# A change to a kernel

A Trainium2 kernel in raw Bass. Each change is traced through the code before it is run; then its result is given, and at the end why.

## The inputs

From the reference program:

~~~python
kernel_name = 'mk_xattn_ffn_d1_seqx_r4_51f25f'
~~~

The reference program's inputs, by name, type and shape:

~~~text
x: float32 [4, 512, 512]
itok_BxS_13_99985: int32 [4, 512]
ctx_2048: float32 [4, 512, 512]
L0_ffn_router_w: float32 [8, 512]
L0_ffn_wg: float32 [8, 512, 512]
L0_ffn_wu: float32 [8, 512, 512]
L0_ffn_wd: float32 [8, 512, 512]
~~~

## The kernel

This version passes the check below. Parts that the changes do not touch are left out, as marked.

~~~python
from contextlib import ExitStack
import concourse.bass as bass
from concourse import mybir
ALU = mybir.AluOpType
ACT = mybir.ActivationFunctionType
X = mybir.AxisListType.X
F32 = mybir.dt.float32
F32R = mybir.dt.float32r
BF16 = mybir.dt.bfloat16
F16 = mybir.dt.float16
I8 = mybir.dt.int8
I16 = mybir.dt.int16
I32 = mybir.dt.int32
U32 = mybir.dt.uint32
P = 128
N = 2048
D = 512
K = D // P
# ... lines 19 to 25 stand in the diff
QMAX = 127.0
CAP = N + P
FILLER_BLOCK = E2 * CAP
SCRATCH_ROWS = FILLER_BLOCK + P
ROW = D + 8
RSTD, INV, SCALE, NEG, TOKEN, CUBE, RATIO = range(D, D + 7)
BEYOND = 1.0e9
# ... lines 33 to 39 stand in the diff
WIDTH = D + 2 * E2
CR_TICK = FOLD - 1
SOLO = range(FOLD + 4, 16)
# ... lines 43 to 49 stand in the diff
assert len(ORDER) == TICKS + ABOVE
X_MATRIX = 19
X_USERS = range(RING - 1, B1, RING)
SUM_PIECES = 4
EXTRA_CUTS = (0, 704, 1376, 2048)
# ... lines 55 to 61 left out
def moe_program(nc, x_in, tokens_in, ctx_in, ctx_rows_in, router_in, weights_in, out):
    with ExitStack() as whole:
        stack = [whole]
        def sb(name, shape, dt):
            return stack[-1].enter_context(nc.sbuf_tensor(name, shape, dt))
        def sem(name):
            return whole.enter_context(nc.semaphore(name))
        x1_rows = nc.dram_tensor("x1_rows", [SCRATCH_ROWS, ROW], F32).ap()
        banks = whole.enter_context(nc.psum_tensor("banks", [P, 8 * D], F32))
# ... lines 71 to 87 stand in the diff
        ones16 = sb("ones16", [P, P], BF16)
# ... lines 89 to 95 stand in the diff
        token1_i = sb("token1_i", [P, TILES], I32)
        token_ids = sb("token_ids", [P, TILES], I32)
        at_least = sb("at_least", [P, (E1 + 1) * TILES], F32)
        member = sb("member", [P, E1 * TILES], F32)
        scan = sb("scan", [P, E1 * TILES], F32)
        earlier = sb("earlier", [P, E1 * TILES], F32)
        placed = sb("placed", [P, E1 * TILES], F32)
        place = sb("place", [P, TILES], F32)
# ... lines 104 to 109 left out
        gather1 = sb("gather1", [P, B1], I32)
        expert1_f = sb("expert1_f", [P, B1], F32)
# ... lines 112 to 119 stand in the diff
        w_scale = sb("w_scale", [P, MATS], F32)
# ... lines 121 to 134 left out
        early_full = sb("early_full", [P, E2], I32)
        expert_block = sb("expert_block", [P, E2], F32)
# ... lines 137 to 148 stand in the diff
        expert2 = [sb(f"expert2_{i}", [P, 1], I32) for i in range(2)]
        run_last = sb("run_last", [P, RUNS], F32)
# ... lines 151 to 160 stand in the diff
        fac = [sb(f"fac{i}", [P, 3], F32) for i in range(2)]
        with ExitStack() as inner:
            stack.append(inner)
            h = sb("h", [P, D], F32)
# ... lines 165 to 170 stand in the diff
        relu, relu2 = sb("relu", [P, D], F32), sb("relu2", [P, D], F32)
# ... lines 172 to 178 stand in the diff
        row_hot = spare(12, TILES * P, F16).rearrange("p (t r) -> p t r", t=TILES)
        block_hot = spare(13, TILES * B1, F16).rearrange("p (t b) -> p t b", t=TILES)
        ones_wide = spare(14, 2 * E1 * TILES, F32)
# ... lines 182 to 198 left out
        def cols_of(slots, col, n=1):
            if slots[0] < EARLY:
                tile, first = staged[slots[0] // 3], slots[0] % 3
            else:
                tile, first = late_rows, slots[0] - EARLY
            if len(slots) == 1:
                return tile[:, first * ROW + col:first * ROW + col + n]
            three = tile[:, first * ROW:(first + len(slots)) * ROW].rearrange("p (s c) -> p s c", c=ROW)
            return three[:, :, col:col + n]
# ... lines 208 to 216 left out
        counts_ps, mean_ps, logits_ps = bank[6][:, 0:E2], bank[6], bank[7]
        tT_ps = bank[0][:, 0:D // 4].bitcast(BF16)
        g_ps, u_ps = [bank[4], bank[3]], [bank[1], bank[2]]
# ... lines 220 to 226 stand in the diff
            return halves.rearrange("p (c t two) -> p c two t", two=2, t=P)[:, k // 2, k % 2, :]
        def down_bank(b):
            return {B2 - 2: u_ps[1], B2 - 1: g_ps[1]}.get(b, d_ps[b % 2])
        made, token_in, router_landed = sem("made"), sem("token_in"), sem("router_landed")
        iota_read, part_made = sem("iota_read"), sem("part_made")
        consts_ready = sem("consts_ready")
        ctx_in_sem = [sem(f"ctx_in{e}") for e in range(E1)]
# ... lines 234 to 245 left out
        dve_part, act_part, cut_ready = sem("dve_part"), sem("act_part"), sem("cut_ready")
# ... lines 247 to 255 left out
        y_ready, x1_ready, mean2_ready, norm2 = (sem(n) for n in ("y_ready", "x1_ready", "mean2_ready", "norm2"))
        squares_ready, largest_ready = sem("squares_ready"), sem("largest_ready")
# ... lines 258 to 266 left out
        filler_out, masked_ready, late_token_ready = (sem(n) for n in ("filler_out", "masked_ready", "late_token_ready"))
# ... lines 268 to 273 stand in the diff
        prod_ready, amax_ready, inv_ready, r_scale_ready, out_scale_ready = (
            sem(n) for n in ("prod_ready", "amax_ready", "inv_ready", "r_scale_ready", "out_scale_ready"))
        r8_ready, rT_ps_ready, rT_ready = (sem(n) for n in ("r8_ready", "rT_ps_ready", "rT_ready"))
        d_ready, out_ready, out_done = sem("d_ready"), sem("out_ready"), sem("out_done")
# ... lines 278 to 280 left out
        def group_of(s):
            return next(i for i, slots in enumerate(GROUPS) if s in slots)
        def shared(i):
            return sum(j not in SOLO for j in range(i + 1))
# ... lines 285 to 290 stand in the diff
        @block.sync
        def _(sp):
            sp.dma_start(token_ids[:, :], tokens_in).then_inc(token_in, 16)
            sp.dma_start(router[:, :], router_in).then_inc(router_landed, 16)
            def load_context(e):
                sp.dma_start(ctx_raw[e], ctx_in[e]).then_inc(ctx_in_sem[e], 16)
            def load_weights(i):
                if i in (2, 3):
                    sp.dma_start(staged_of(i), weights_in[ORDER[i]]).then_inc(staged_early_in[i - 2], 16)
                    return
                if i >= 4:
                    last = i - 4 if i < 6 else i - 2
# ... lines 303 to 317 left out
            for i in range(4, len(ORDER)):
# ... lines 319 to 326 left out
                if i == 8:
                    heads = x1_rows[0:FILLER_BLOCK].rearrange("(e c) w -> c e w", c=CAP)
                    sp.dma_start(heads[0:P], filler[:, None, :].to_broadcast([P, E2, ROW])).then_inc(filler_out, 16)
                if i == FIRST_PIECE[0] + ABOVE + 1:
                    sp.wait_ge(ctx_lo_ready, E1)
                    sp.dma_start(extra, weights_in[EXTRA[0]]).then_inc(extra_in, 16)
                    load_rows(3)
                if i == FIRST_PIECE[1] + ABOVE + 1:
# ... lines 335 to 342 stand in the diff
            for s in range(EARLY):
                if s % 3 == 0:
                    sp.wait_ge(dve_part, shared(len(ORDER) - 2 + s // 3))
                    sp.wait_ge(act_part, len(ORDER) - 1 + s // 3)
                load(s)
            sp.wait_ge(slots_ready, 2)
            for b in range(B1 - ROWS, B1):
# ... lines 350 to 357 stand in the diff
            pool.reg_mov(last_token, N - 1)
            pool.reg_mov(last_place, SCRATCH_ROWS - 1)
            pool.iota(iota_i[:, :], [[1, P]], base=0, channel_multiplier=0).then_inc(made, 1)
            pool.iota(token1_i[:, :], [[P, TILES]], base=1, channel_multiplier=1).then_inc(made, 1)
            pool.memset(ones_wide, 1.0).then_inc(made, 1)
            pool.memset(before[:, :], 0.0).then_inc(made, 1)
            pool.memset(ones[:, :], 1.0).then_inc(made, 1)
            pool.wait_ge(made, 4)
# ... lines 366 to 368 left out
            pool.wait_ge(made, 7)
            pool.affine_select(ident[:, :], ident[:, :], [[-1, P]], ALU.not_equal, 1.0, base=0,
                               channel_multiplier=1).then_inc(made, 1)
            pool.wait_ge(iota_read, 1)
            pool.memset(part_of_block, 1.0 / P).then_inc(part_made, 1)
            pool.memset(half_powers[:, :], -0.5).then_inc(made, 1)
            pool.memset(minus_one[:, :], -1.0).then_inc(made, 1)
            pool.memset(expert_step[:, :], 1.0).then_inc(made, 1)
# ... lines 377 to 394 stand in the diff
                if not 0 <= b < B1:
                    return
                if b == RING - 1:
                    pool.wait_ge(ctx_lo_ready, 2)
                if b >= RING:
                    pool.wait_ge(x1_ready, b - RING + 1)
# ... lines 401 to 468 left out
            def place(b):
# ... lines 470 to 513 left out
            def factors_of(group):
# ... lines 515 to 524 stand in the diff
                if late:
                    which = slice(slots[0] - EARLY, slots[-1] + 1 - EARLY)
                    pool.tensor_scalar(step[:, which, None], cols_of(slots, RATIO), 1.0, 1.0 / QMAX, ALU.max,
                                       ALU.mult).then_inc(sizes, 1)
                    pool.wait_ge(sizes, done + 1)
                    pool.tensor_tensor(cube[:, which], step[:, which], step[:, which], ALU.mult).then_inc(sizes, 1)
                    pool.wait_ge(sizes, done + 2)
                    pool.tensor_tensor(cube[:, which], cube[:, which], step[:, which], ALU.mult).then_inc(sizes, 1)
                    done += 3
                    pool.wait_ge(sizes, done)
                    cubes = cube[:, which, None]
                pool.tensor_tensor(cap_scale[:, few, None], cubes, gu, ALU.mult).then_inc(sizes, 1)
                pool.tensor_tensor(down_size[:, few, None], cubes, gud, ALU.mult).then_inc(sizes, 1)
# ... lines 538 to 544 stand in the diff
                    pool.tensor_tensor(late_token[:, which, None], cols_of(slots, TOKEN).bitcast(I32),
                                       masked[:, which, None], ALU.add).then_inc(late_token_ready, 1)
# ... lines 547 to 588 left out
        def _(act):
# ... lines 590 to 808 left out
        def _(dve):
# ... lines 810 to 841 left out
            wide = [P, E1, TILES]
# ... lines 843 to 852 left out
            wide = [P, TILES, B1]
# ... lines 854 to 858 left out
            for first, end in HOT_TILES:
                wide = [P, end - first, P]
# ... lines 861 to 870 left out
            wide = [P, B1, E1 - 1]
# ... lines 872 to 877 left out
            dve.tensor_scalar(valid[:, :], table_ps, 0.0, None, ALU.is_gt).then_inc(table_read, 1)
            dve.wait_ge(made, 8)
            dve.tensor_copy(ident16[:, :], ident[:, :])
# ... lines 881 to 887 stand in the diff
                              ALU.add).then_inc(consts_ready, 1)
# ... lines 889 to 891 left out
            dve.tensor_tensor(router3, router3, router_sum[:, None, :].to_broadcast([P, K, E2]),
                              ALU.subtract).then_inc(centred, 1)
            def low_half(e, part):
# ... lines 895 to 897 left out
                ins = dve.tensor_tensor(whole_chunks(ctx_lo, e)[:, two],
# ... lines 899 to 902 left out
            def sides_of_router():
                wide = [P, E1, K, E2]
# ... lines 905 to 1070 left out
            def next_link(ins):
                count[0] += 1
# ... lines 1073 to 1123 stand in the diff
                next_link(dve.tensor_scalar(early_full[:, :], counts_ps, 1.0 / P, 0.5 / P - 0.5, ALU.mult, ALU.add))
                after_links()
                dve.sem_inc(counts_read, 1)
                dve.tensor_tensor(early_delta[:, 1:E2], expert_block[:, 1:], early_full[:, 0:E2 - 1], ALU.subtract)
# ... lines 1128 to 1168 stand in the diff
                next_link(dve.tensor_tensor(gu, gate_mean, gate_mean, ALU.mult))
                yield
                after_links()
                next_link(dve.scalar_tensor_tensor(gu, gu, EPS * EPS, up_mean, ALU.mult, ALU.mult))
                yield
# ... lines 1174 to 1184 stand in the diff
                    dve.wait_ge(hT_ready, B1)
                dve.tensor_scalar(t8[b % 2][:, :], cols_of([b], 0, D), cols_of([b], NEG), cols_of([b], SCALE),
                                  ALU.add, ALU.mult).then_inc(t8_ready, 1)
            def product_of(b):
                if not 0 <= b < B2:
                    return
                dve.wait_ge(u_ready, b + 1)
# ... lines 1192 to 1225 left out
            def first_factors():
                slots = list(GROUPS[0])
                few = slice(slots[0], slots[-1] + 1)
                gu, gud = (by_slot[0][:, i * EARLY:i * EARLY + len(slots), None] for i in (0, 1))
# ... lines 1230 to 1288 left out
            for t in range(2, TICKS):
# ... lines 1290 to 1348 left out
                if t in EXTRA_TOTAL:
# ... lines 1350 to 1355 stand in the diff
                    cut(t + ABOVE)
# ... lines 1357 to 1381 left out
            quantise(3)
# ... lines 1383 to 1389 stand in the diff
            quantise(4)
            next(late)
# ... lines 1392 to 1415 left out
        def _(pe):
# ... lines 1417 to 1425 left out
            def table_part(first, end):
                for t in range(first, end):
                    last = pe.matmul(bank[6][:, 0:B1], row_hot[:, t, :], block_hot[:, t, :],
                                     start=(t == 0), stop=(t == TILES - 1))
                return last
            for i, (first, end) in enumerate(HOT_TILES):
                pe.wait_ge(hot_ready, i + 1)
                last = table_part(first, end)
# ... lines 1434 to 1439 left out
            def transpose1(ps, src):
                for k in range(K):
                    last = pe.transpose(ps[:, k * P:(k + 1) * P], src[:, k * P:(k + 1) * P], ident[:, :])
# ... lines 1443 to 1537 left out
            def second_product(b):
# ... lines 1539 to 1543 left out
                if b == B1 - 2:
                    def ahead(n):
                        if n == 2:
                            transpose_p(B1 - 1)
                if b == B1 - 1:
                    pe.wait_ge(pT_hi_ready, B1)
                    def ahead(n):
# ... lines 1551 to 1569 left out
            def logits(b):
# ... lines 1571 to 1579 left out
                for k in range(K):
                    last = pe.matmul(logits_ps[:, 0:E2], x1T[:, k * P:(k + 1) * P],
# ... lines 1582 to 1599 left out
            def transpose2(ps, src):
                for c in range(K // 2):
# ... lines 1602 to 1614 stand in the diff
                if not 0 <= b < B2:
# ... lines 1616 to 1630 stand in the diff
                pe.wait_ge(t8_ready, b + 1)
# ... lines 1632 to 1638 left out
            def gate_product(b):
# ... lines 1640 to 1644 left out
                if b == 0:
                    pe.wait_ge(cut_ready, MATS - 1)
# ... lines 1647 to 1653 stand in the diff
                if b >= 2:
                    pe.wait_ge(prod_ready, b - 1)
                if b == 0:
# ... lines 1657 to 1663 stand in the diff
                pe.wait_ge(r8_ready, b + 1)
# ... lines 1665 to 1669 left out
            def transpose_last(half):
                pe.wait_ge(r8_ready, B2 + half)
# ... lines 1672 to 1677 left out
            def down_product(b):
# ... lines 1679 to 1690 left out
                ahead = None
# ... lines 1692 to 1698 stand in the diff
                              start=True, stop=True)
# ... lines 1700 to 1816 left out
~~~

## The check

Each version is built for the chip and then run in the instruction-level simulator with its race detector on. The run must end, and the outputs must be finite and agree with the reference within bounds. A version can fail by a data race, a semaphore race, a deadlock, NaN or inf, wrong values, a read of memory that it has not written, or a refusal by the build. The simulator fills memory that was never written with NaN and refuses most reads of bytes that still belong to an earlier tile.

## Change 1, to the kernel above

~~~diff
--- before.py
+++ after.py
@@ -19,7 +19,11 @@
 TILES = N // P
 E1, E2 = 4, 8
 B1 = TILES + E1 - 1
-B2 = TILES + E2 - 1
+HALF = P // 2
+SPLITS = E2 // 2
+SPLIT = TILES
+B2 = SPLIT + SPLITS
+assert 2 * B2 >= (N + E2 * (HALF - 1)) // HALF
 MATS = 3 * E2
 ID_STEP = 25000 // E1
 EPS = 1e-5
@@ -33,7 +37,7 @@
 MASKED = 1 << 20
 EARLY, EARLY_AFTER = 5, 14
 FULL = 9
-RUNS = 2 * E2 + 1
+RUNS = 2 * (E2 + 1)
 DVE_COLS = 512
 FOLD = 5
 LEFT, RIGHT = E2, E2 + D
@@ -43,7 +47,11 @@
 RING, ROWS = 5, 3
 WARM_UP = (9, 3)
 TICKS, STEPS = B1 + 1, B2 + 5
-GROUPS = [range(0, 3), range(3, EARLY), range(EARLY, FULL), range(9, 11), range(11, 15), range(15, 19), range(19, B2)]
+GROUPS = [range(0, 3), range(3, EARLY), range(EARLY, FULL), range(9, 11), range(11, 15), range(15, 18), range(18, B2)]
+LATE = B2 - EARLY
+SECOND, PLACE0 = 32, 2
+SPLIT_PLACE = 2 * (SPLIT - EARLY) + PLACE0
+FAR = 1 << 17
 EXTRA = (21, 22)
 ORDER = [m for m in range(MATS) if m not in EXTRA]
 ABOVE = 2
@@ -71,17 +79,9 @@
         bank = [banks[:, i * D:(i + 1) * D] for i in range(8)]
         ternary = sb("ternary", [P, MATS * K * D], BF16)
         staged = [sb(f"staged{i}", [P, K * D], F32) for i in range(2)]
-        x = [sb(f"x{i}", [P, D], F32) for i in range(RING - 1)]
-        x = [tile[:, :] for tile in x]
-        hT_hi = sb("hT_hi", [P, D], F32R)
-        p = sb("p", [P, D], F32)
-        pT_hi, pT_lo = sb("pT_hi", [P, D], F32R), sb("pT_lo", [P, D], F32R)
         row = [sb(f"row{i}", [P, ROW], F32) for i in range(ROWS)]
-        squares = sb("squares", [P, D], F32)
-        filler = sb("filler", [P, ROW], F32)
         ident = sb("ident", [P, P], F32)
         ident16 = sb("ident16", [P, P], BF16)
-        before = sb("before", [P, P], F32)
         before16 = sb("before16", [P, P], BF16)
         from16 = sb("from16", [P, P], BF16)
         ones = sb("ones", [P, P], F32)
@@ -89,7 +89,6 @@
         iota_i = sb("iota_i", [P, P], I32)
         part_of_block = iota_i[:, :].bitcast(F32)
         iota = sb("iota", [P, P], F32)
-        iota16 = sb("iota16", [P, P], F16)
         half_powers = sb("half_powers", [P, 2], F32)
         minus_one = sb("minus_one", [P, B2], F32)
         token1 = sb("token1", [P, TILES], F32)
@@ -112,8 +111,6 @@
         expert1 = sb("expert1", [P, B1], I32)
         router = sb("router", [P, K * E2], F32)
         router_sum = sb("router_sum", [P, E2], F32)
-        abs_sum = sb("abs_sum", [P, 2 * len(ORDER)], F32)
-        dump = sb("dump", [P, K * D // SUM_PIECES], BF16)
         extra_sum = sb("extra_sum", [P, 2 * SUM_PIECES], F32)
         fence = sb("fence", [P, 8], F32)
         w_mean = sb("w_mean", [P, MATS], F32)
@@ -137,12 +134,18 @@
         early_first = sb("early_first", [P, E2 + 1], F32)
         early_capped = sb("early_capped", [P, E2 + 1], F32)
         early_left = sb("early_left", [P, E2], F32)
-        taken_full_ends = sb("taken_full_ends", [P, 3 * E2], I32)
+        early_taken = sb("early_taken", [P, E2], F32)
+        half_end, pair_end = sb("half_end", [P, E2], I32), sb("pair_end", [P, E2], I32)
         late_first = sb("late_first", [P, RUNS], F32)
-        early_reached, late_reached = sb("early_reached", [P, E2 + 2], F32), sb("late_reached", [P, RUNS + 2], F32)
-        early_delta, late_delta = sb("early_delta", [P, E2 + 2], F32), sb("late_delta", [P, RUNS + 2], F32)
-        expert_step = sb("expert_step", [P, RUNS], F32)
-        in_run = [sb(f"in_run{i}", [P, RUNS], F32) for i in range(2)]
+        early_reached, late_reached = sb("early_reached", [P, E2 + 2], F32), sb("late_reached", [P, RUNS + 1], F32)
+        early_delta = sb("early_delta", [P, E2 + 2], F32)
+        expert_step = sb("expert_step", [P, E2], F32)
+        run_halves, run_floor = sb("run_halves", [P, RUNS - 1], F32), sb("run_floor", [P, RUNS - 1], F32)
+        run_start, run_shift = sb("run_start", [P, RUNS], F32), sb("run_shift", [P, RUNS + 1], F32)
+        run_expert = sb("run_expert", [P, RUNS], F32)
+        half_place, reach, half_row = (sb(n, [P, 1], F32) for n in ("half_place", "reach", "half_row"))
+        reach_parts = sb("reach_parts", [P, 3], F32)
+        in_run = [sb(f"in_run{i}", [P, RUNS + 1], F32) for i in range(2)]
         picked = [sb(f"picked{i}", [P, RUNS + 2], F32) for i in range(2)]
         slot_block = [sb(f"slot_block{i}", [P, 2], F32) for i in range(2)]
         base = [sb(f"base{i}", [P, 1], I32) for i in range(2)]
@@ -151,10 +154,10 @@
         begins = sb("begins", [P, 1], F32)
         gu_mean, gud_mean = sb("gu_mean", [P, RUNS], F32), sb("gud_mean", [P, RUNS], F32)
         slot_means = [sb("slot_means0", [P, 2], F32), sb("slot_means1", [P, 3], F32)]
-        spread = scan[:, 0:3 * (B2 - EARLY)]
-        by_slot = [member[:, 0:2 * EARLY], sb("by_slot1", [P, 3 * (B2 - EARLY)], F32)]
-        masked, late_token = earlier[:, 0:B2 - EARLY].bitcast(I32), sb("late_token", [P, B2 - EARLY], I32)
-        step, cube = placed[:, 0:B2 - EARLY], placed[:, 32:32 + B2 - EARLY]
+        spread = [scan[:, 0:2 * EARLY], iota_i[:, 0:2 * 3 * LATE].bitcast(F32)]
+        by_slot = [member[:, 0:2 * EARLY], sb("by_slot1", [P, 3 * LATE], F32)]
+        masked, late_token = earlier[:, 0:LATE].bitcast(I32), sb("late_token", [P, LATE], I32)
+        step, cube = placed[:, 0:LATE], placed[:, 32:32 + LATE]
         cap_scale, down_size = sb("cap_scale", [P, B2], F32), sb("down_size", [P, B2], F32)
         least_max = sb("least_max", [P, B2], F32)
         out_scale = sb("out_scale", [P, B2], F32)
@@ -165,6 +168,17 @@
             hT_lo = sb("hT_lo", [P, D], F32R)
             ctx_hi = sb("ctx_hi", [P, E1 * K * WIDTH], F32R)
             ctx_lo = sb("ctx_lo", [P, E1 * K * WIDTH], F32R)
+            x = [sb(f"x{i}", [P, D], F32) for i in range(RING - 1)]
+            x = [tile[:, :] for tile in x]
+            hT_hi = sb("hT_hi", [P, D], F32R)
+            p = sb("p", [P, D], F32)
+            pT_hi, pT_lo = sb("pT_hi", [P, D], F32R), sb("pT_lo", [P, D], F32R)
+            squares = sb("squares", [P, D], F32)
+            filler = sb("filler", [P, ROW], F32)
+            dump = sb("dump", [P, K * D // SUM_PIECES], BF16)
+            before = sb("before", [P, P], F32)
+            iota16 = sb("iota16", [P, P], F16)
+            abs_sum = sb("abs_sum", [P, 2 * len(ORDER)], F32)
             stack.pop()
         t8 = [sb(f"t8_{i}", [P, D], I8) for i in range(2)]
         qT = [sb(f"qT{i}", [P, D], BF16) for i in range(2)]
@@ -172,7 +186,8 @@
         prod = [sb(f"prod{i}", [P, D], F32) for i in range(2)]
         r8 = sb("r8", [P, D], I8)
         rT = [sb(f"rT{i}", [P, D], BF16) for i in range(2)]
-        late_rows = sb("late_rows", [P, (B2 - EARLY) * ROW], F32)
+        late_rows = sb("late_rows", [P, LATE * ROW], F32)
+        twin = [sb(f"twin{i}", [P, 3 * K * D], BF16) for i in range(SPLITS)]
         def spare(matrix, n, dt):
             first = matrix * K * D
             return ternary[:, first:first + n].bitcast(dt)
@@ -220,7 +235,11 @@
         rT_ps, d_ps = bank[7][:, 0:D // 4].bitcast(BF16), [bank[5], bank[6]]
         last_ps = [rT_ps[:, 0:P], tT_ps[:, 0:P]]
         router_ps = bank[4][:, 0:E2]
-        by_slot_ps = [bank[7][:, 256:256 + 2 * EARLY], bank[0][:, 256:256 + 3 * (B2 - EARLY)]]
+        by_slot_ps = [bank[7][:, 256:256 + 2 * EARLY], bank[0][:, 256:256 + 3 * LATE]]
+        def of_experts(table):
+            return table[:, 0:RUNS].rearrange("p (r e) -> p r e", r=2)[:, :, 0:E2]
+        def left_over(table):
+            return table[:, 0:RUNS].rearrange("p (r e) -> p r e", r=2)[:, :, E2:]
         def pairs(transposed):
             return transposed.bitcast(I8)
         def side(halves, k):
@@ -268,6 +287,8 @@
         slots_ready, experts2_ready, blocks_ready = (sem(n) for n in ("slots_ready", "experts2_ready", "blocks_ready"))
         spread_ready, by_slot_ready = sem("spread_ready"), sem("by_slot_ready")
         x1_in = [sem(f"x1_in{s}") for s in range(B2)]
+        twin_in = [sem(f"twin_in{i}") for i in range(SPLITS)]
+        halves_made = sem("halves_made")
         first_sizes, sizes = sem("first_sizes"), sem("sizes")
         t8_ready, tT_ready, qT_ready = (sem(n) for n in ("t8_ready", "tT_ready", "qT_ready"))
         g_ready, u_ready, relu_ready, relu2_ready = (sem(n) for n in ("g_ready", "u_ready", "relu_ready", "relu2_ready"))
@@ -285,6 +306,8 @@
         def sizes_of(group):
             early = group_of(EARLY) - 1
             return 3 * min(group, early) + 6 * max(group - early, 0)
+        def rows_of(s):
+            return 16 if s < SPLIT else 32
         def norm2_at(b):
             return 7 * min(b, EARLY_AFTER + 1) + 5 * max(b - EARLY_AFTER - 1, 0)
         block = whole.enter_context(nc.Block())
@@ -335,8 +358,19 @@
                     sp.wait_ge(extra_part, SCALE_PIECES)
                     sp.dma_start(extra, weights_in[EXTRA[1]]).then_inc(extra_in, 16)
             def load(s):
-                first = sp.value_load(base[s >= EARLY][s:s + 1, 0:1], min_val=0, max_val=SCRATCH_ROWS - P)
+                place = s if s < EARLY else s - EARLY
+                first = sp.value_load(base[s >= EARLY][place:place + 1, 0:1], min_val=0, max_val=SCRATCH_ROWS - P)
                 sp.dma_start(cols_of([s], 0, ROW), x1_rows[bass.ds(first, P)]).then_inc(x1_in[s], 16)
+            def load_half(s, half):
+                place = s - EARLY + half * SECOND
+                first = sp.value_load(base[1][place:place + 1, 0:1], min_val=0, max_val=SCRATCH_ROWS - HALF)
+                sp.dma_start(cols_of([s], 0, ROW)[half * HALF:(half + 1) * HALF],
+                             x1_rows[bass.ds(first, HALF)]).then_inc(x1_in[s], 16)
+            def copy_matrices(s):
+                place = s - EARLY + SECOND
+                e = sp.value_load(expert2[1][place:place + 1, 0:1], min_val=0, max_val=E2 - 1)
+                sp.dma_start(twin[s - SPLIT][:, :], ternary[:, bass.ds(e * (3 * K * D), 3 * K * D)])\
+                    .then_inc(twin_in[s - SPLIT], 16)
             sp.wait_ge(slots_ready, 1)
             for b in range(EARLY_AFTER - ROWS + 1, EARLY_AFTER + 1):
                 sp.wait_ge(row_out[b % ROWS], landed(b))
@@ -350,8 +384,16 @@
                 sp.wait_ge(row_out[b % ROWS], landed(b))
             sp.wait_ge(y_ready, B1)
             sp.wait_ge(filler_out, 32)
-            for s in range(EARLY, B2):
+            for s in range(EARLY, SPLIT):
                 load(s)
+            sp.wait_ge(experts2_ready, 2)
+            sp.wait_ge(cut_ready, MATS)
+            sp.wait_ge(x1_ready, B1)
+            sp.wait_ge(largest_ready, B1)
+            for s in range(SPLIT, B2):
+                for half in range(2):
+                    load_half(s, half)
+                copy_matrices(s)
         @block.gpsimd
         def _(pool):
             last_token, last_place = pool.alloc_register("last_token"), pool.alloc_register("last_place")
@@ -377,18 +419,21 @@
             pool.memset(filler[:, :], 1.0).then_inc(made, 1)
             pool.wait_ge(made, 11)
             pool.memset(expert_step[:, 0:1], 0.0).then_inc(made, 1)
-            pool.memset(expert_step[:, E2:E2 + 1], 1.0 - E2).then_inc(made, 1)
-            pool.memset(expert_step[:, 2 * E2:], 0.0).then_inc(made, 1)
             pool.memset(early_first[:, 0:1], 0.0).then_inc(made, 1)
-            pool.memset(late_first[:, 0:1], float(EARLY)).then_inc(made, 1)
-            for runs, reached, delta in ((E2, early_reached, early_delta), (RUNS, late_reached, late_delta)):
-                pool.memset(reached[:, runs:runs + 1], 0.0).then_inc(made, 1)
-                pool.memset(delta[:, runs:runs + 1], 0.0).then_inc(made, 1)
-                pool.memset(delta[:, runs + 1:], 1.0).then_inc(made, 1)
+            pool.memset(early_reached[:, E2:E2 + 1], 0.0).then_inc(made, 1)
             pool.memset(early_delta[:, 0:1], 0.0).then_inc(made, 1)
-            pool.memset(gu_mean[:, 2 * E2:], 1.0).then_inc(made, 1)
-            pool.memset(run_last[:, 2 * E2:], float(FILLER_BLOCK)).then_inc(made, 1)
-            pool.memset(gud_mean[:, 2 * E2:], 1.0).then_inc(made, 1)
+            pool.memset(early_delta[:, E2:E2 + 1], 0.0).then_inc(made, 1)
+            pool.memset(early_delta[:, E2 + 1:], 1.0).then_inc(made, 1)
+            pool.memset(late_first[:, 0:1], float(PLACE0)).then_inc(made, 1)
+            pool.memset(late_reached[:, RUNS:], 0.0).then_inc(made, 1)
+            pool.memset(run_shift[:, RUNS:], 1.0).then_inc(made, 1)
+            pool.memset(run_halves[:, E2:E2 + 1], 0.0).then_inc(made, 1)
+            pool.memset(run_floor[:, 0:E2], 0.0).then_inc(made, 1)
+            pool.memset(run_floor[:, E2:E2 + 1], float(SPLIT_PLACE)).then_inc(made, 1)
+            pool.memset(run_floor[:, E2 + 1:], 0.0).then_inc(made, 1)
+            for table, value in ((run_start, FILLER_BLOCK // HALF), (run_last, FILLER_BLOCK), (run_expert, 0),
+                                 (gu_mean, 1), (gud_mean, 1)):
+                pool.memset(left_over(table), float(value)).then_inc(made, 1)
             for r in row:
                 pool.memset(r[:, RATIO + 1:], 0.0).then_inc(made, 1)
             def gather(b):
@@ -515,10 +560,10 @@
                 slots = list(GROUPS[group])
                 few = slice(slots[0], slots[-1] + 1)
                 late = slots[0] >= EARLY
-                first, n = (EARLY, B2 - EARLY) if late else (0, EARLY)
+                first, n = (EARLY, LATE) if late else (0, EARLY)
                 gu, gud = (by_slot[late][:, i * n + slots[0] - first:i * n + slots[-1] + 1 - first, None] for i in (0, 1))
                 for s in slots:
-                    pool.wait_ge(x1_in[s], 16)
+                    pool.wait_ge(x1_in[s], rows_of(s))
                 pool.wait_ge(by_slot_ready, late + 1)
                 done = sizes_of(group - 1)
                 cubes = cols_of(slots, CUBE)
@@ -538,7 +583,7 @@
                 pool.wait_ge(sizes, done + 1)
                 pool.tensor_tensor(least_max[:, few], cap_scale[:, few], minus_one[:, few], ALU.pow).then_inc(sizes, 1)
                 if slots[0] == EARLY:
-                    pool.tensor_scalar(masked[:, :], by_slot[1][:, 2 * n:3 * n], token1[:, 0:1], float(MASKED),
+                    pool.tensor_scalar(masked[:, :], by_slot[1][:, 2 * n:3 * n], half_row[:, 0:1], float(MASKED),
                                        ALU.is_ge, ALU.mult).then_inc(masked_ready, 1)
                 if late:
                     pool.wait_ge(masked_ready, 1)
@@ -881,7 +926,6 @@
             dve.tensor_copy(before16[:, :], before[:, :])
             dve.tensor_scalar(expert_block[:, :], iota[:, 0:E2], float(CAP // P), 1.0, ALU.mult, ALU.add)
             dve.tensor_copy(early_reached[:, E2 + 1:], token1[:, 0:1])
-            dve.tensor_copy(late_reached[:, RUNS + 1:], token1[:, 0:1])
             dve.tensor_copy(ones16[:, :], ones[:, :])
             dve.tensor_scalar(from16[:, :], before[:, :], -1.0, 1.0, ALU.mult, ALU.add)
             dve.tensor_scalar(ebase16[:, :], iota[:, 0:E2], float(CAP // P), 1.0, ALU.mult,
@@ -1073,51 +1117,91 @@
                 ins.then_inc(chain, 1)
             def after_links():
                 dve.wait_ge(chain, count[0])
-            def slot_tables(late, runs, reached, first, delta):
-                one, pick = in_run[late], picked[late]
+            def half_constants():
+                at = token1[:, 0:1]
+                first_split = SPLIT - EARLY
+                dve.tensor_scalar(reach_parts[:, 0:1], at, first_split + 0.5, -float(HALF), ALU.is_lt, ALU.mult)
+                dve.tensor_scalar(reach_parts[:, 1:2], at, SECOND + 0.5, float(FAR), ALU.is_gt, ALU.mult)
+                dve.tensor_scalar(reach_parts[:, 2:3], at, SECOND + first_split + 0.5, -float(FAR), ALU.is_gt, ALU.mult)
+                dve.tensor_scalar(half_place[:, :], at, SECOND + 0.5, float(1 - 2 * SECOND), ALU.is_gt, ALU.mult)
+                dve.tensor_scalar(half_row[:, :], at, HALF + 0.5, -float(HALF), ALU.is_gt, ALU.mult)
+                dve.tensor_copy(of_experts(run_expert), iota[:, None, 0:E2].to_broadcast([P, 2, E2]))\
+                    .then_inc(halves_made, 1)
+                dve.wait_ge(halves_made, 1)
+                dve.tensor_reduce(reach[:, :], reach_parts[:, :], X, ALU.add)
+                dve.scalar_tensor_tensor(half_place[:, :], at, 2.0, half_place[:, :], ALU.mult, ALU.add)
+                dve.tensor_tensor(half_row[:, :], half_row[:, :], at, ALU.add).then_inc(halves_made, 1)
+                dve.wait_ge(halves_made, 2)
+                dve.tensor_copy(in_run[1][:, RUNS:], half_place[:, :]).then_inc(halves_made, 1)
+            def early_tables():
+                one, pick = in_run[0], picked[0]
                 after_links()
-                next_link(dve.tensor_scalar(reached[:, 0:runs], first[:, 0:runs], token1[:, 0:1], None, ALU.is_lt))
+                next_link(dve.tensor_scalar(early_reached[:, 0:E2], early_first[:, 0:E2], token1[:, 0:1], None,
+                                            ALU.is_lt))
                 yield
                 after_links()
-                dve.tensor_tensor_reduce(pick[:, 0:runs + 2], reached[:, :], delta[:, :], 1.0, 0.0,
-                                         ALU.mult, ALU.add, slot_block[late][:, 0:1])
-                next_link(dve.tensor_tensor(one[:, 0:runs], reached[:, 0:runs], reached[:, 1:runs + 1], ALU.subtract))
+                dve.tensor_tensor_reduce(pick[:, 0:E2 + 2], early_reached[:, :], early_delta[:, :], 1.0, 0.0,
+                                         ALU.mult, ALU.add, slot_block[0][:, 0:1])
+                next_link(dve.tensor_tensor(one[:, 0:E2], early_reached[:, 0:E2], early_reached[:, 1:E2 + 1],
+                                            ALU.subtract))
                 yield
                 after_links()
-                if late:
-                    next_link(dve.tensor_tensor_reduce(picked[0][:, 0:runs], one[:, 0:runs], run_last[:, 0:runs],
-                                                       1.0, 0.0, ALU.mult, ALU.add, begins[:, 0:1]))
-                    after_links()
-                    dve.scalar_tensor_tensor(base[1][:, :], slot_block[1][:, 0:1], float(P), begins[:, 0:1],
-                                             ALU.mult, ALU.min).then_inc(slots_ready, 1)
-                else:
-                    dve.tensor_scalar(base[0][:, :], slot_block[0][:, 0:1], float(P), None,
-                                      ALU.mult).then_inc(slots_ready, 1)
-                next_link(dve.tensor_tensor_reduce(pick[:, 0:runs], reached[:, 0:runs], expert_step[:, 0:runs],
-                                                   1.0, 0.0, ALU.mult, ALU.add, slot_block[late][:, 1:2]))
+                dve.tensor_scalar(base[0][:, :], slot_block[0][:, 0:1], float(P), None, ALU.mult).then_inc(slots_ready, 1)
+                next_link(dve.tensor_tensor_reduce(pick[:, 0:E2], early_reached[:, 0:E2], expert_step[:, 0:E2],
+                                                   1.0, 0.0, ALU.mult, ALU.add, slot_block[0][:, 1:2]))
                 yield
                 after_links()
-                dve.tensor_copy(expert2[late][:, :], slot_block[late][:, 1:2]).then_inc(experts2_ready, 1)
-                yield
-            def slot_factors(late, runs, slots):
-                one, n = in_run[late], len(slots)
+                dve.tensor_copy(expert2[0][:, :], slot_block[0][:, 1:2]).then_inc(experts2_ready, 1)
+                yield
+            def late_tables():
+                one, pick = in_run[1], picked[1]
+                after_links()
+                dve.tensor_scalar(late_reached[:, 0:RUNS], late_first[:, :], half_place[:, 0:1], None, ALU.is_le)
+                next_link(dve.tensor_tensor(run_shift[:, 0:RUNS], run_start[:, :], late_first[:, :], ALU.subtract))
+                yield
+                after_links()
+                next_link(dve.tensor_tensor(one[:, 0:RUNS], late_reached[:, 0:RUNS], late_reached[:, 1:RUNS + 1],
+                                            ALU.subtract))
+                yield
+                after_links()
+                dve.tensor_tensor_reduce(pick[:, 0:RUNS + 1], one[:, :], run_shift[:, :], 1.0, 0.0,
+                                         ALU.mult, ALU.add, slot_block[1][:, 0:1])
+                next_link(dve.tensor_tensor_reduce(picked[0][:, 0:RUNS], one[:, 0:RUNS], run_last[:, :],
+                                                   1.0, 0.0, ALU.mult, ALU.add, begins[:, 0:1]))
+                after_links()
+                dve.scalar_tensor_tensor(base[1][:, :], slot_block[1][:, 0:1], float(HALF), begins[:, 0:1],
+                                         ALU.mult, ALU.min).then_inc(slots_ready, 1)
+                next_link(dve.tensor_tensor_reduce(pick[:, 0:RUNS], one[:, 0:RUNS], run_expert[:, :],
+                                                   1.0, 0.0, ALU.mult, ALU.add, slot_block[1][:, 1:2]))
+                yield
+                after_links()
+                dve.tensor_copy(expert2[1][:, :], slot_block[1][:, 1:2]).then_inc(experts2_ready, 1)
+                yield
+            def slot_factors(late, runs, n):
+                one = in_run[late]
                 after_links()
                 dve.tensor_tensor_reduce(picked[late][:, 0:runs], one[:, 0:runs], gu_mean[:, 0:runs], 1.0, 0.0,
                                          ALU.mult, ALU.add, slot_means[late][:, 0:1])
                 next_link(dve.tensor_tensor_reduce(picked[1 - late][:, 0:runs], one[:, 0:runs], gud_mean[:, 0:runs],
                                                    1.0, 0.0, ALU.mult, ALU.add, slot_means[late][:, 1:2]))
-                kinds = 2
                 if late:
-                    kinds = 3
                     dve.wait_ge(slots_ready, 2)
-                    next_link(dve.scalar_tensor_tensor(slot_means[1][:, 2:3], slot_block[1][:, 0:1], float(P),
+                    next_link(dve.scalar_tensor_tensor(slot_means[1][:, 2:3], slot_block[1][:, 0:1], float(HALF),
                                                        base[1][:, 0:1], ALU.mult, ALU.subtract))
                 yield
                 after_links()
-                wide = [P, kinds, n]
-                dve.tensor_tensor(spread[:, 0:kinds * n].rearrange("p (k s) -> p k s", k=kinds),
-                                  ident[:, None, slots[0]:slots[0] + n].to_broadcast(wide),
-                                  slot_means[late][:, :, None].to_broadcast(wide), ALU.mult).then_inc(spread_ready, 1)
+                if late:
+                    wide = [P, 2, 3, n]
+                    dve.tensor_tensor(spread[1].rearrange("p (h k s) -> p h k s", h=2, k=3),
+                                      ident[:, 0:2 * SECOND].rearrange("p (h s) -> p h s", h=2)[:, :, None, 0:n]
+                                      .to_broadcast(wide),
+                                      slot_means[1][:, None, :, None].to_broadcast(wide), ALU.mult)\
+                        .then_inc(spread_ready, 1)
+                else:
+                    wide = [P, 2, n]
+                    dve.tensor_tensor(spread[0].rearrange("p (k s) -> p k s", k=2),
+                                      ident[:, None, 0:n].to_broadcast(wide),
+                                      slot_means[0][:, :, None].to_broadcast(wide), ALU.mult).then_inc(spread_ready, 1)
                 yield
             def early_slots():
                 dve.wait_ge(counted, EARLY_AFTER + 1)
@@ -1128,41 +1212,46 @@
                 next_link(dve.tensor_tensor_scan(early_first[:, 1:], early_full[:, :], expert_block[:, :], 0.0,
                                                  ALU.add, ALU.subtract))
                 yield
-                yield from slot_tables(0, E2, early_reached, early_first, early_delta)
+                yield from early_tables()
                 next_link(dve.tensor_scalar(early_capped[:, :], early_first[:, :], float(EARLY), None, ALU.min))
                 yield
                 after_links()
                 next_link(dve.tensor_tensor(early_left[:, :], early_capped[:, 1:], expert_block[:, :], ALU.add))
                 yield
                 after_links()
-                next_link(dve.tensor_tensor(taken_full_ends[:, 0:E2], early_left[:, :], early_capped[:, 0:E2],
-                                            ALU.subtract))
+                next_link(dve.tensor_tensor(early_taken[:, :], early_left[:, :], early_capped[:, 0:E2], ALU.subtract))
                 yield
                 after_links()
-                next_link(dve.tensor_scalar(late_delta[:, 0:1], taken_full_ends[:, 0:1], -1.0 - EARLY, None, ALU.add))
+                next_link(dve.tensor_scalar(run_start[:, 0:E2], early_taken[:, :], float(P // HALF), None, ALU.mult))
                 yield
             def late_slots():
-                at = taken_full_ends
+                singles = slice(E2 + 1, 2 * E2 + 1)
                 dve.wait_ge(counted, B1)
-                next_link(dve.tensor_scalar(run_last[:, 0:2 * E2].rearrange("p (r e) -> p r e", r=2),
-                                            counts_ps[:, None, :].to_broadcast([P, 2, E2]), -float(P), None, ALU.add))
-                dve.tensor_scalar(at[:, E2:2 * E2], counts_ps, 1.0 / P, 0.5 / P - 0.5, ALU.mult, ALU.add)
-                next_link(dve.tensor_scalar(at[:, 2 * E2:], counts_ps, 1.0 / P, 0.5 - 0.5 / P, ALU.mult, ALU.add))
+                next_link(dve.tensor_scalar(half_end[:, :], counts_ps, 1.0 / HALF, 0.5 - 0.5 / HALF, ALU.mult, ALU.add))
+                dve.tensor_scalar(run_last[:, 0:E2], counts_ps, reach[:, 0:1], -float(HALF), ALU.add, ALU.add)
+                next_link(dve.tensor_scalar(run_last[:, singles], counts_ps, -float(HALF), None, ALU.add))
                 yield
                 after_links()
                 dve.sem_inc(counts_read, 1)
-                next_link(dve.tensor_tensor_scan(late_first[:, 1:], at[:, E2:], at[:, 0:2 * E2], float(EARLY),
-                                                 ALU.add, ALU.subtract))
-                dve.tensor_tensor(late_delta[:, 1:2 * E2], at[:, 1:2 * E2], at[:, E2:3 * E2 - 1], ALU.subtract)
-                dve.tensor_scalar(late_delta[:, 2 * E2:RUNS], at[:, 3 * E2 - 1:], -1.0, float(FILLER_BLOCK // P),
-                                  ALU.mult, ALU.add)
-                yield
-                yield from slot_tables(1, RUNS, late_reached, late_first, late_delta)
-                yield from slot_factors(1, RUNS, range(EARLY, B2))
+                next_link(dve.tensor_scalar(pair_end[:, :], half_end[:, :], 0.5, -0.25, ALU.mult, ALU.add))
+                dve.tensor_scalar(run_start[:, singles], half_end[:, :], 1.0, -1.0, ALU.mult, ALU.add)
+                yield
+                after_links()
+                dve.scalar_tensor_tensor(run_halves[:, 0:E2], pair_end[:, :], 2.0, run_start[:, 0:E2],
+                                         ALU.mult, ALU.subtract)
+                next_link(dve.scalar_tensor_tensor(run_halves[:, E2 + 1:], pair_end[:, :], -2.0, half_end[:, :],
+                                                   ALU.mult, ALU.add))
+                yield
+                after_links()
+                next_link(dve.tensor_tensor_scan(late_first[:, 1:], run_halves[:, :], run_floor[:, :], float(PLACE0),
+                                                 ALU.add, ALU.max))
+                yield
+                yield from late_tables()
+                yield from slot_factors(1, RUNS, LATE)
             def mean_products():
                 means = w_mean[:, :].rearrange("p (e k) -> p k e", k=3)
                 wide = [P, 2, E2]
-                gu, gud = (m[:, 0:2 * E2].rearrange("p (r e) -> p r e", r=2) for m in (gu_mean, gud_mean))
+                gu, gud = of_experts(gu_mean), of_experts(gud_mean)
                 gate_mean, up_mean, down_mean = (means[:, k:k + 1, :].to_broadcast(wide) for k in range(3))
                 dve.wait_ge(w_mean_ready, len(ORDER))
                 dve.wait_ge(extra_mean_ready, len(EXTRA))
@@ -1174,11 +1263,11 @@
                 after_links()
                 next_link(dve.scalar_tensor_tensor(gud, gu, EPS / QMAX, down_mean, ALU.mult, ALU.mult))
                 yield
-                yield from slot_factors(0, E2, range(EARLY))
+                yield from slot_factors(0, E2, EARLY)
             def quantise(b):
                 if not 0 <= b < B2:
                     return
-                dve.wait_ge(x1_in[b], 16)
+                dve.wait_ge(x1_in[b], rows_of(b))
                 if b >= 2:
                     dve.wait_ge(tT_ready, b - 1)
                 else:
@@ -1350,6 +1439,8 @@
                     extra_total(EXTRA_TOTAL[t], t + 1 + ABOVE)
                 if t in EXTRA_CUT:
                     extra_cut(EXTRA_CUT[t])
+                if t == FOLD + 5:
+                    half_constants()
                 if 2 < t != B1 - 1:
                     cut(t + ABOVE - 1)
                 if t == B1 - 2:
@@ -1383,7 +1474,7 @@
             late = late_slots()
             next(late)
             product_of(1)
-            for _ in range(4):
+            for _ in range(6):
                 next(late)
             largest_product(1)
             product_scale(1)
@@ -1602,13 +1693,20 @@
                     last = pe.transpose(ps[:, c * P:(c + 1) * P],
                                         src[:, 2 * c * P:2 * (c + 1) * P].bitcast(BF16), ident16[:, :])
                 return last
-            def product2(ps, left, e, kind, ahead=None):
+            def product2(ps, left, b, kind, ahead=None):
+                e = ffn_expert[b]
                 for k in range(K):
                     if k == K // 2 and ahead is not None:
                         ahead()
-                    last = pe.matmul(ps[:, :], side(left[:, :], k),
-                                     ternary[:, bass.ds(e * (3 * K * D) + (kind * K + k) * D, D)],
-                                     start=(k == 0), stop=(k == K - 1))
+                    rows, columns = side(left[:, :], k), bass.ds(e * (3 * K * D) + (kind * K + k) * D, D)
+                    if b < SPLIT:
+                        last = pe.matmul(ps[:, :], rows, ternary[:, columns], start=(k == 0), stop=(k == K - 1))
+                    else:
+                        pe.matmul(ps[0:HALF, :], rows[:, 0:HALF], ternary[:, columns],
+                                  start=(k == 0), stop=(k == K - 1))
+                        last = pe.matmul(ps[HALF:P, :], rows[:, HALF:P],
+                                         twin[b - SPLIT][:, (kind * K + k) * D:(kind * K + k + 1) * D],
+                                         start=(k == 0), stop=(k == K - 1))
                 return last
             ffn_expert = {}
             def load_ffn_expert(b):
@@ -1616,15 +1714,21 @@
                     return
                 if b in (0, EARLY):
                     pe.wait_ge(experts2_ready, 1 if b < EARLY else 2)
-                ffn_expert[b] = pe.value_load(expert2[b >= EARLY][b:b + 1, 0:1], min_val=0, max_val=E2 - 1)
+                place = b if b < EARLY else b - EARLY
+                ffn_expert[b] = pe.value_load(expert2[b >= EARLY][place:place + 1, 0:1], min_val=0, max_val=E2 - 1)
             def spread_means(late):
                 if late:
                     pe.wait_ge(counts_read, 2)
                 else:
                     pe.wait_ge(x1_ready, B1)
                 pe.wait_ge(spread_ready, late + 1)
-                n = 3 * (B2 - EARLY) if late else 2 * EARLY
-                pe.matmul(by_slot_ps[late], ones[:, :], spread[:, 0:n], start=True, stop=True).then_inc(blocks_ready, 1)
+                if late:
+                    n = 3 * LATE
+                    pe.matmul(by_slot_ps[1][0:HALF], ones[:, 0:HALF], spread[1][:, 0:n], start=True, stop=True)
+                    last = pe.matmul(by_slot_ps[1][HALF:P], ones[:, HALF:P], spread[1][:, n:], start=True, stop=True)
+                else:
+                    last = pe.matmul(by_slot_ps[0], ones[:, :], spread[0], start=True, stop=True)
+                last.then_inc(blocks_ready, 1)
             def transpose_q(b):
                 if not 0 <= b < B2:
                     return
@@ -1647,7 +1751,9 @@
                     pe.wait_ge(p_ready, B1)
                 if b == 1:
                     pe.wait_ge(x1_ready, B1)
-                product2(g_ps[b % 2], qT[b % 2], ffn_expert[b], 0).then_inc(g_ready, 1)
+                if b >= SPLIT:
+                    pe.wait_ge(twin_in[b - SPLIT], 16)
+                product2(g_ps[b % 2], qT[b % 2], b, 0).then_inc(g_ready, 1)
             def up_product(b):
                 if not 0 <= b < B2:
                     return
@@ -1657,7 +1763,7 @@
                     pe.wait_ge(pT_lo_ready, B1)
                 if b == 1:
                     pe.wait_ge(x1_ready, B1)
-                product2(u_ps[b % 2], qT[b % 2], ffn_expert[b], 1).then_inc(u_ready, 1)
+                product2(u_ps[b % 2], qT[b % 2], b, 1).then_inc(u_ready, 1)
             def transpose_r(b):
                 if not 0 <= b < B2:
                     return
@@ -1692,7 +1798,7 @@
                 if b == B2 - 1:
                     def ahead():
                         pe.wait_ge(rT_ready, B2 + 1)
-                product2(down_bank(b), rT[b % 2], ffn_expert[b], 2, ahead=ahead).then_inc(d_ready, 1)
+                product2(down_bank(b), rT[b % 2], b, 2, ahead=ahead).then_inc(d_ready, 1)
             def warm_up(n):
                 for _ in range(n):
                     pe.matmul(bank[3][:, :], iota16[:, :], iota16[:, None, :].to_broadcast([P, K, P]),
~~~

### Trace

1. Diff, hunk by hunk.
- Constants: HALF 64, SPLIT 16, SPLITS 4, B2 23 to 20, RUNS 17 to 18, LATE 15, SECOND 32, PLACE0 2, SPLIT_PLACE 24, FAR 131072, new GROUPS.
- SBUF: `x`, `hT_hi`, `p`, `pT_*`, `squares`, `filler`, `dump`, `before`, `iota16`, `abs_sum` move into the inner stack. `twin` (4 x 12288 B) is added after `late_rows`. `spread[1]` moves onto `iota_i`. New run tables appear.
- Semaphores: `twin_in`, `halves_made`; `x1_in[s]` reaches 32 for s >= 16.
- SP: half loads and `copy_matrices`. Pool: new memsets, `half_row` in the mask.
- DVE: `half_constants`, split table generators, `late_slots`, six `next(late)`. PE: split `product2`, two-part `spread_means`, twin wait.

2. Overlay. The inner stack is h 0..2048, hT_lo ..4096, ctx_hi ..37888, ctx_lo ..71680, x ..79872, hT_hi ..81920, p ..83968, pT ..88064, squares ..90112, filler ..92192, dump ..93216, before ..93728, iota16 ..93984, abs_sum ..94160. The outer stack is t8, qT, relu, prod, r8, rT up to 13824, late_rows 15 x 2080 up to 45024, twins up to 94176. Hence the moved buffers lie under twin 2 and twin 3 only.
Can a twin DMA overwrite a live one? SP waits for `y_ready` B1 (PE is past pT and ctx), `x1_ready` B1 (x consumed), `filler_out` 32, `cut_ready` MATS (weight sums and dump consumed) and the last `row_out` (statistics, hence squares, finished). `before` is copied early. `iota16` feeds `warm_up`, whose calls are left out; any call before the last y product is covered.

3. Space. The moved buffers total 22480 B, and the overlay grows from 71680 to 94176. The net is 16 B plus a few hundred bytes of tables. The full total cannot be formed from the printed lines.

4. Places. `token1[:, 0]` is p+1. `half_place` for partitions 0..14 is 2p+2; for partition 32+j it is 2(33+j)-63 = 2j+3. Slot 5 therefore owns places 2 and 3, slot 15 owns 22 and 23, slot 16 owns 24 and 25, slot 19 owns 30... `2*14+2` = 30 and 31. The starting place of slot 16 equals SPLIT_PLACE.

5. Runs. `half_end` is ceil(counts/64): for counts 64m it rounds m+0.492 to m, for 64m+1 it rounds m+0.508 to m+1. `pair_end` rounds m-0.25 or m+0.25 to m. Pairs start at 2*early_taken. The scan adds lengths and takes the max with 24 at index 8, so run 8 is filler and singles begin at 24 or later. At most 8 singles fit places 24..31. If pairs pass 24, the total is at most 39-10 = 29 halves of 30. Starts are monotone, so `one` is a one-hot vector.

6. Bases. Slots below 16 load 128 rows: partitions 0..10 get reach -64, so the limit is counts-128. Partitions 32..42 get +FAR, so their overlap is 0. Partitions 11..14 and 43..46 get reach 0 and the limit counts-64. Does partition 43 cancel? at = 44 exceeds 43.5, so FAR-FAR = 0. The mask compares the overlap with `half_row` 1..64, and an overlap for a pair is below 64. Short singles reach back into the filler rows and mask them. Filler runs clamp to FILLER_BLOCK, legal for both loads.

7. DVE ordering. In `late_slots` the singles of `run_start` are written after the `pair_end` link. The next step reads only `run_start[:, 0:E2]`, and `run_shift` comes after later links on the in-order queue. `half_constants` waits at 1 and 2 between dependent ops. `in_run[1][:, RUNS:]` is consumed many waits later. Column 18 of `run_shift` and `late_reached` is memset by Pool. Pool now makes 18 increments there in place of 15. No DVE wait on `made` that would cover them is printed.

8. Generators. Formerly 5 of 8 yields were taken before `largest_product(1)`; now 7 of 10. Three remain in both cases. The early generator keeps its yield count.

9. `spread[1]`: 2x3x15 = 90 words within the 128 of `iota_i`. `part_of_block` is read for counts, and DVE waits `counted` B1 before this write. Operands have three free dimensions. The two matmuls write partitions 0..63 and 64..127 of bank 0; the Trainium skill's PSUM page puts zero regions at bank x quadrant, so their start flags do not meet.

10. `product2` for b >= 16: two interleaved groups in one bank, quadrants 0-1 and 2-3, each with its own start at k=0. Output partitions start at 0 and 64, legal column positions. For the same reason as in step 9 neither clears the other. The twin is waited for at the gate; up and down follow on PE. The copy reads `ternary` after all 24 cuts, and its expert comes from partition place+32.

11. Semaphores on loads: two DMAs give 32, and both DVE and Pool wait `rows_of(s)`. Group 15..17 waits 16, 32, 32. No SP wait depends on a slot-16 result, so no cycle shows.

12. Parity of B2. `down_bank` gives B2-2 `u_ps[1]` and B2-1 `g_ps[1]`. Formerly blocks 21 and 22: block 22 used banks 4 and 1, so banks 2 and 3 were free. Now block 19 uses g bank 3 and u bank 2, while down(18) writes bank 2. Could down(18) overwrite u(19) before `product_of(19)` reads it? It is safe if PE issues the last transposes first: they wait `r8_ready` >= 20, which implies product 19 is done. The PE step order and the head of `down_product` are left out. down(19) into bank 3 is behind its own chain. This stays open rather than proven.

13. Weighing. Index arithmetic, mask, overlay and DVE chain all hold on the printed lines. The riskiest new access is the twin DMA over the former attention buffers, closed by `sp.wait_ge(x1_ready, B1)` with `cut_ready` MATS and `y_ready` B1. The bank-2 reuse under even B2 is the main residual risk, and would show first as a data race. No printed line makes it certain, so a pass is forecast with reserve.

Verdict before the run: it passes the check (chance of passing: 60 in 100).

### Result

The version failed with a data race.

~~~text
PsumBankConflict: PSUM bank conflict (core 0): PE WRITE(banks) and the earlier DVE READ(banks) both use PSUM bank 2, partitions 0-31, and nothing orders them: the earlier instruction is DVE instruction #613 and engine PE is only synchronized with DVE instructions through #612.
Prior Instruction I-3393 : DVE TensorTensor wait:S[r8_ready]>=18 out=[dt.float32@prod1_set:[[512, 128], [1, 512]]] in=[dt.float32@banks_set+1024:[[4096, 128], [1, 512]], dt.float32@relu2_set:[[512, 128], [1, 512]]] op=AluOpType.mult  update:S[prod_ready]++1
Current Instruction I-8695 :  PE Matmult out=[dt.float32@banks_set+1024:[[4096, 64], [1, 512]]] in=[dt.bfloat16@ternary_set:R[PE_tmp_8693][[49152, 128], [1, 512]], dt.bfloat16@rT0_set:[[512, 128], [2, 64]]] start_tensor_calc=True stop_tensor_calc=False tile_size=(128, 64) tile_position=(0, 0) 
~~~

## Trying a fix

Step 12 found this. DVE #613 is `product_of(19)` reading bank 2; I-8695 is `down_product(18)` writing `u_ps[1]`, synchronized only through #612. Even `B2` leaves block 19 on banks 3 and 2, so both entries of `down_bank` must follow the parity of `B2`, to banks 1 and 4.

~~~diff
--- before.py
+++ after.py
@@ -246,5 +246,5 @@
             return halves.rearrange("p (c t two) -> p c two t", two=2, t=P)[:, k // 2, k % 2, :]
         def down_bank(b):
-            return {B2 - 2: u_ps[1], B2 - 1: g_ps[1]}.get(b, d_ps[b % 2])
+            return {B2 - 2: u_ps[B2 % 2], B2 - 1: g_ps[B2 % 2]}.get(b, d_ps[b % 2])
         made, token_in, router_landed = sem("made"), sem("token_in"), sem("router_landed")
         iota_read, part_made = sem("iota_read"), sem("part_made")
~~~

Block 18 is the last user of banks 1 and 4. Product 18 is finished before `down_product(18)` gets its transposed input, so both banks are free for the last two outputs. No count or space changes. The readers likely take their bank from `down_bank`; a left-out line that names a bank directly, or a fault in the final outputs that the race hid, is the remaining risk. A pass is likely. Chance of passing: 84 in 100.

The patched version passed the check.

The run confirms that the even-`B2` bank choice was the fault. The patch cures it by moving the write to a free bank, with no added wait and the change kept; it was not run on a chip. The cause's "both entries of `down_bank` must follow" is too strong: `g_ps[1]` was already safe, as step 12 says of bank 3, and its move was not tested alone. That readers take their bank from `down_bank` is a guess at left-out lines.

## Why change 1 failed

The rule is in the Trainium skill's PSUM page: a TensorE write and a VectorE read of one bank and quadrant must be ordered. The chain behind `rT` of block 18 reaches `r8_ready` 19, so it covers the products up to 18 and not product 19.

With `B2` = 23 the same entry was safe: block 21 wrote over its own, already consumed up bank, and block 22 used `u_ps[0]`.

The fault can show on a chip too.

The trace in hindsight. Step 12 found the right pair: "Could down(18) overwrite u(19) before `product_of(19)` reads it?" It then leaned on "It is safe if PE issues the last transposes first", and step 13 let a pass be forecast over that open condition.

The printed code does not give that order, since the PE step order and the head of `down_product` are left out; the message settles it. `pe.wait_ge(r8_ready, b + 1)` in `transpose_r` gives down 18 a bound of 19 only. The value that covers block 19 is asked for in `transpose_last`, `pe.wait_ge(r8_ready, B2 + half)`. The printed hook `if b == B2 - 1:` with `pe.wait_ge(rT_ready, B2 + 1)` puts the wait for the last half in the down product after this one; it does not show where `transpose_last` is issued. The step had already noted that under the former odd `B2` banks 2 and 3 were free.

The patched version passed with no other line altered. Step 12's other remark holds: down 19 in bank 3 follows its own chain. The byte sums of steps 2 and 3 and the yield counts of step 8 also recount correctly.

To carry over. When a change alters the parity of a block count, recompute every bank chosen by `b % 2` beside any fixed choice for the last blocks. For each reused bank, check that the waits of the writer's engine, up to the write, cover the last reader's index.
